# A change to a kernel

A Trainium2 kernel in Tile. Each change is traced through the code before it is run; then its result is given, and at the end why.

## The inputs

From the reference program:

~~~python
kernel_name = 'mk_xattn_seq_d4_seqx_r4_b829f0'
~~~

The reference program's inputs, by name, type and shape:

~~~text
x: float32 [8, 100, 512]
ctx_2048: float32 [8, 361, 512]
mask_Bx1xSxS2_ff0: float32 [8, 1, 100, 361]
L0_xattn_Wq: float32 [512, 512]
L0_xattn_bq: float32 [512]
L0_xattn_Wk: float32 [512, 128]
L0_xattn_bk: float32 [128]
L0_xattn_Wv: float32 [512, 128]
L0_xattn_bv: float32 [128]
L0_xattn_Wo: float32 [512, 512]
L0_xattn_bo: float32 [512]
L0_xattn_gamma: float32 [512]
L0_xattn_beta: float32 [512]
L1_xattn_ln1_w: float32 [512]
L1_xattn_ln1_b: float32 [512]
L1_xattn_ln2_w: float32 [512]
L1_xattn_ln2_b: float32 [512]
L1_xattn_maa_x: float32 [512]
L1_xattn_maa_w: float32 [512]
L1_xattn_maa_k: float32 [512]
L1_xattn_maa_v: float32 [512]
L1_xattn_maa_r: float32 [512]
L1_xattn_maa_g: float32 [512]
L1_xattn_maa_w1: float32 [512, 160]
L1_xattn_maa_w2: float32 [5, 32, 512]
L1_xattn_time_decay: float32 [512]
L1_xattn_decay_w1: float32 [512, 64]
L1_xattn_decay_w2: float32 [64, 512]
L1_xattn_faaaa: float32 [32, 16, 1]
L1_xattn_Wr: float32 [512, 512]
L1_xattn_Wk: float32 [512, 512]
L1_xattn_Wv: float32 [512, 512]
L1_xattn_Wg: float32 [512, 512]
L1_xattn_Wo: float32 [512, 512]
L1_xattn_gn_w: float32 [512]
L1_xattn_gn_b: float32 [512]
L1_xattn_fmaa_k: float32 [512]
L1_xattn_fmaa_r: float32 [512]
L1_xattn_fWk: float32 [512, 512]
L1_xattn_fWr: float32 [512, 512]
L1_xattn_fWv: float32 [512, 512]
L2_xattn_w_q: float32 [512, 512]
L2_xattn_w_k: float32 [512, 512]
L2_xattn_w_v: float32 [512, 512]
L2_xattn_w_o: float32 [512, 512]
L2_xattn_alpha: float32 []
L3_xattn_ln1_scale: float32 [512]
L3_xattn_ln1_offset: float32 [512]
L3_xattn_wq1: float32 [512, 2048]
L3_xattn_bq1: float32 [2048]
L3_xattn_wk1: float32 [512, 2048]
L3_xattn_bk1: float32 [2048]
L3_xattn_wv1: float32 [512, 2048]
L3_xattn_bv1: float32 [2048]
L3_xattn_wo1: float32 [2048, 512]
L3_xattn_bo1: float32 [512]
L3_xattn_bias_k1: float32 [1, 1, 16, 128]
L3_xattn_bias_v1: float32 [1, 1, 16, 128]
L3_xattn_ln2_scale: float32 [512]
L3_xattn_ln2_offset: float32 [512]
L3_xattn_wq2: float32 [512, 2048]
L3_xattn_bq2: float32 [2048]
L3_xattn_wk2: float32 [512, 2048]
L3_xattn_bk2: float32 [2048]
L3_xattn_wv2: float32 [512, 2048]
L3_xattn_bv2: float32 [2048]
L3_xattn_wo2: float32 [2048, 512]
L3_xattn_bo2: float32 [512]
L3_xattn_bias_k2: float32 [1, 1, 16, 128]
L3_xattn_bias_v2: float32 [1, 1, 16, 128]
L3_xattn_ln_mlp_scale: float32 [512]
L3_xattn_ln_mlp_offset: float32 [512]
L3_xattn_w_fc1: float32 [512, 2048]
L3_xattn_b_fc1: float32 [2048]
L3_xattn_w_fc2: float32 [2048, 512]
L3_xattn_b_fc2: float32 [512]
~~~

## The kernel

This version passes the check below. Parts that the changes do not touch are left out, as marked.

~~~python
from contextlib import ExitStack
import numpy as np
import concourse.bass as bass
import concourse.tile as tile
from concourse import mybir
from concourse._compat import with_exitstack
from concourse.masks import make_identity
F32 = mybir.dt.float32
AF = mybir.ActivationFunctionType
ALU = mybir.AluOpType
AX = mybir.AxisListType
PSUM = bass.MemoryType.PSUM
P = 128
B, L, C, S = 8, 100, 512, 361
T = B * L
NC = C // P
HB = B // 2
HT = HB * L
BLK = ((0, 128), (128, 128), (256, S - 256))
KB = 121
FLT_MAX = 3.4028234663852886e38
PV = [
# ... lines 23 to 33 left out
PV_AT, PV_N = {}, 0
# ... lines 35 to 37 left out
RV = [
# ... lines 39 to 41 left out
RV_AT, RV_N = {}, 0
# ... lines 43 to 46 left out
def kernel_body(ctx: ExitStack, tc: tile.TileContext, d: dict, out: bass.AP):
    nc = tc.nc
    const = ctx.enter_context(tc.tile_pool(name="const", bufs=1))
    xpool = ctx.enter_context(tc.tile_pool(name="xres", bufs=1))
    ident = const.tile([P, P], F32, tag="ident", name="ident")
    make_identity(nc, ident)
    pv = const.tile([P, PV_N], F32, tag="pv", name="pv")
    nc.sync.dma_start(out=pv, in_=d["pvec"])
    eps6 = const.tile([P, 1], F32, tag="eps6", name="eps6")
    nc.vector.memset(eps6, 1e-6)
    eps5 = const.tile([P, 1], F32, tag="eps5", name="eps5")
    nc.vector.memset(eps5, 1e-5)
    alpha = const.tile([P, 1], F32, tag="alpha", name="alpha")
    mv = const.tile([L, B, 2], F32, tag="mv", name="mv")
    rstd = const.tile([L, B], F32, tag="rstd", name="rstd")
    def col(name, c):
        at = PV_AT[name] + c
        return pv[:, at : at + 1]
    def row_bcast(dst, name, parts, lo=0, n=None):
        at, size = RV_AT[name]
        n = size if n is None else n
        nc.sync.dma_start(out=dst, in_=d["rvec"][0:1, at + lo : at + lo + n].to_broadcast([parts, n]))
    row_bcast(alpha, "L2_xattn_alpha", P)
    x = [xpool.tile([L, C], F32, tag=f"x{b}", name=f"x{b}") for b in range(B)]
    def load(pool, name, k, n, tag, lo=None):
        t = pool.tile([P, k, n], F32, tag=tag, name=tag)
        src = d[name] if lo is None else d[name][:, lo : lo + n]
        nc.sync.dma_start(out=t, in_=src.rearrange("(c p) n -> p c n", p=P))
        return t
    def mm_sum(dst, pairs):
        for i, (lt, r) in enumerate(pairs):
            nc.tensor.matmul(dst, lhsT=lt, rhs=r, start=(i == 0), stop=(i == len(pairs) - 1))
    def stats(pool, b, into=None):
        st = pool.tile([L, 6], F32, tag="bnst", name="bnst")
        nc.vector.bn_stats(st, x[b])
        nc.vector.bn_aggr((mv if into is None else into)[:, b, :], st)
    def finish_stats(eps):
        nc.scalar.activation(rstd, mv[:, :, 1], AF.Sqrt, bias=eps[:L], scale=1.0)
        nc.vector.reciprocal(rstd, rstd)
    def normalized(dst, b):
        nc.vector.tensor_scalar(
            dst, x[b], mv[:, b, 0:1], rstd[:, b : b + 1], ALU.subtract, ALU.mult
        )
    def to_channels(dst, rows, psum, tag, scale=None, offset=None):
        for h in range(2):
            tiles = [rows(b) for b in range(h * HB, (h + 1) * HB)]
            for c in range(NC):
                pt = psum.tile([P, 512], F32, tag=tag, name="pt")
                for i, t in enumerate(tiles):
                    nc.tensor.transpose(pt[:, i * L : (i + 1) * L], t[:, c * P : (c + 1) * P], ident[:L, :L])
                o = dst[:, c, h * HT : (h + 1) * HT]
                if scale is None:
                    nc.scalar.copy(o, pt[:, :HT])
                else:
                    nc.scalar.activation(o, pt[:, :HT], AF.Identity, scale=col(scale, c), bias=col(offset, c))
    def layer_norm_half(dst, h, pool, psum, tag, scale, offset, bufs=2):
# ... lines 103 to 108 left out
        for i, b in enumerate(bs):
            t = pool.tile([L, C], F32, tag="xhat", name="xhat", bufs=bufs)
            normalized(t, b)
            pt = psum.tile([P, 512], F32, tag=tag, name="pt")
# ... lines 113 to 119 left out
    def layer_norm_channels(dst, pool, psum, tag, scale, offset):
        for b in range(B):
            stats(pool, b)
        finish_stats(eps5)
        def rows(b):
            t = pool.tile([L, C], F32, tag="xhat", name="xhat", bufs=4)
            normalized(t, b)
            return t
        to_channels(dst, rows, psum, tag, scale, offset)
    def transpose_probs(psum, pool, pr, n2):
        pt = psum.tile([P, 512], F32, tag="tp", name="pt")
        for k, n in enumerate((128, 128, n2)):
            nc.tensor.transpose(pt[:n, k * L : (k + 1) * L], pr[:, k * 128 : k * 128 + n], ident[:L, :L])
        at = pool.tile([P, 3, L], F32, tag="probT", name="probT")
        nc.vector.tensor_copy(at[:, 0:2, :].rearrange("p k l -> p (k l)"), pt[:, : 2 * L])
        nc.scalar.copy(at[:n2, 2, :], pt[:n2, 2 * L : 3 * L])
        return at
    NH = 16
    prep = ctx.enter_context(tc.tile_pool(name="prep", bufs=1))
    def prepare(layer, tmp):
        wx = prep.tile([P, NC, NH], F32, tag=f"wx{layer}", name="wx")
        for h in range(NH):
            wq = tmp.tile([P, NC, P], F32, tag="wqx", name="wqx")
            nc.sync.dma_start(out=wq, in_=d[f"L3_xattn_wq{layer}"][h])
            kb = tmp.tile([P, 2, P], F32, tag="kb", name="kb")
# ... lines 145 to 151 left out
        hv = tmp.tile([NH, 3, P], F32, tag="hv", name="hv")
# ... lines 153 to 155 left out
        ch = prep.tile([NH, 1], F32, tag=f"ch{layer}", name="ch")
        nc.vector.tensor_reduce(ch, hv[:, 0], AX.X, ALU.add)
        dv = prep.tile([P, NH], F32, tag=f"dv{layer}", name="dv")
        at, bt = PV_AT[f"L3_xattn_bias_v{layer}"], PV_AT[f"L3_xattn_bv{layer}"]
# ... lines 160 to 163 left out
    folded = ctx.enter_context(tc.tile_pool(name="folded", bufs=1, space=bass.MemoryType.DRAM))
    carry = wctx.enter_context(tc.tile_pool(name="carry", bufs=1))
    mv1 = const.tile([L, B, 2], F32, tag="mv1", name="mv1")
    rstd1 = const.tile([L, B], F32, tag="rstd1", name="rstd1")
    groups = ((0, 1, 2, 3), (4, 5, 6), (7,))
    wpool = wctx.enter_context(tc.tile_pool(name="w", bufs=4))
    with ExitStack() as es:
        p1 = es.enter_context(tc.tile_pool(name="l0_1", bufs=1))
        p2 = es.enter_context(tc.tile_pool(name="l0_2", bufs=2))
        p4 = es.enter_context(tc.tile_pool(name="l0_4", bufs=4))
        ps = es.enter_context(tc.tile_pool(name="l0_ps", bufs=2, space=PSUM))
        NPAIR, PROWS, QR = 4, 800, 115
        row_tiles = [(r, min(QR, PROWS - r)) for r in range(0, PROWS, QR)]
        HV = 17
        keys3 = (0, KB, S - KB)
        wk = load(p1, "L0_xattn_Wk", NC, P, "wk")
        qmask = p1.tile([P, 2], F32, tag="qmask", name="qmask")
        nc.sync.dma_start(out=qmask, in_=d["qmask"])
        kT = p1.tile([P, B, S], F32, tag="kT", name="kT")
        v = p1.tile([KB, B, 3, 8 * HV + 16], F32, tag="v", name="v")
        nc.gpsimd.memset(v, 1.0)
        qb = p1.tile([P, 4, 2], F32, tag="qb", name="qb")
# ... lines 186 to 190 left out
        def evict0(o, i):
            turn0[0] += 1
            if turn0[0] % 2:
                nc.scalar.copy(o, i)
            else:
                nc.vector.tensor_copy(o, i)
        def keys_values(b):
            cx = p2.tile([P, NC, S], F32, tag="cx", name="cx")
# ... lines 199 to 202 left out
            if b == 0:
                wq = load(wpool, "L0_xattn_Wq", NC, C, "w")
                xT = carry.tile([P, NC, T], F32, tag="xa", name="xT")
                nc.sync.dma_start(out=xT, in_=d["xT"].rearrange("(c p) t -> p c t", p=P))
                wv = load(p1, "L0_xattn_Wv", NC, P, "wv")
                bv = p1.tile([P, P], F32, tag="bv", name="bv")
                row_bcast(bv, "L0_xattn_bv", P)
            if b == 1:
# ... lines 211 to 213 left out
                bo = p1.tile([L, C], F32, tag="bo", name="bo")
                row_bcast(bo, "L0_xattn_bo", L)
                gamma = p1.tile([L, C], F32, tag="gamma", name="gamma")
                row_bcast(gamma, "L0_xattn_gamma", L)
                beta = p1.tile([L, C], F32, tag="beta", name="beta")
                row_bcast(beta, "L0_xattn_beta", L)
            pk = ps.tile([P, 512], F32, tag="av", name="pk")
# ... lines 221 to 223 left out
            pw = ps.tile([P, 512], F32, tag="av", name="pw")
# ... lines 225 to 234 left out
        def queries(b, qz):
            for g in range(4):
                if g == 2:
                    yield
                pq = ps.tile([P, 512], F32, tag="av", name="pq")
# ... lines 240 to 250 left out
        def masks(b):
            tiles = []
            for r0, n in row_tiles:
                mk = p2.tile([QR, S], F32, tag="mask", name="mask", bufs=6)
# ... lines 255 to 263 left out
        def scores(b, t, qz):
            r0, n = row_tiles[t]
            banks = []
            for p in range(NPAIR):
                ch = slice(32 * p, 32 * p + 32)
                sc = ps.tile([P, 512], F32, tag="sc", name="sc", bufs=4)
# ... lines 270 to 276 left out
        def softmaxed(t, sc, mk):
            n = row_tiles[t][1]
            pr = p4.tile([QR, S], F32, tag="pr", name="pr", bufs=6)
            nm = p4.tile([QR, 1], F32, tag="nm", name="nm", bufs=6)
            nc.vector.tensor_tensor_reduce(
                out=pr[:n], in0=sc[:n, :S], in1=mk[t][:n], scale=-1.0, scalar=FLT_MAX,
                op0=ALU.add, op1=ALU.min, accum_out=nm[:n],
            )
            nc.scalar.activation(pr[:n], pr[:n], AF.Exp, bias=nm[:n], scale=-1.0)
            return pr
        def turned(t, p, pr, at):
            r0, n = row_tiles[t]
            pt = ps.tile([P, 512], F32, tag="tp", name="pt")
            for k, lo in enumerate(keys3):
                nc.tensor.transpose(pt[:KB, k * n : (k + 1) * n], pr[:n, lo : lo + KB], ident[:n, :n])
            turn0[0] = p
            evict0(at[:, :, r0 : r0 + n], pt[:KB, : 3 * n].rearrange("p (k r) -> p k r", r=n))
        def finish(bs):
            cols = slice(bs[0], bs[-1] + 1)
            nc.scalar.activation(rstd[:, cols], mv[:, cols, 1], AF.Sqrt, bias=eps6[:L], scale=1.0)
            nc.vector.reciprocal(rstd[:, cols], rstd[:, cols])
            for b in bs:
                yield
                nc.vector.scalar_tensor_tensor(x[b], x[b], mv[:, b, 0:1], gamma, ALU.subtract, ALU.mult)
                nc.vector.scalar_tensor_tensor(x[b], x[b], rstd[:, b : b + 1], beta, ALU.mult, ALU.add)
                stats(p2, b, mv1)
            nc.scalar.activation(rstd1[:, cols], mv1[:, cols, 1], AF.Sqrt, bias=eps5[:L], scale=1.0)
            nc.vector.reciprocal(rstd1[:, cols], rstd1[:, cols])
        def values(b, par, ats, y):
            av = ps.tile([P, 512], F32, tag="av", name="av")
# ... lines 307 to 313 left out
            ac = p2.tile([P, HT], F32, tag="ac", name="ac", bufs=1)
            evict0(ac, av[:, :HT])
            yield
            pt = ps.tile([P, 512], F32, tag="av", name="pty")
# ... lines 318 to 320 left out
            rs = p2.tile([L, 4, NPAIR], F32, tag="rs", name="rs")
# ... lines 322 to 329 left out
            pt = ps.tile([P, 512], F32, tag="av", name="pty")
            for c in range(NC):
                nc.tensor.transpose(pt[:, c * L : (c + 1) * L], y[:, c * P : (c + 1) * P], ident[:L, :L])
            yT = p2.tile([P, NC, L], F32, tag="yT", name="yT", bufs=1)
            nc.scalar.copy(yT.rearrange("p c l -> p (c l)"), pt[:, :HT])
            yield
            po = ps.tile([P, 512], F32, tag="av", name="po")
# ... lines 337 to 344 left out
        def fold(left, right, dst):
            a, b_ = load(wpool, left, NC, C, "w"), load(wpool, right, NC, C, "w")
            for c in range(NC):
                pt = ps.tile([P, 512], F32, tag="av", name="pf")
                mm_sum(pt, [(a[:, i, c * P : (c + 1) * P], b_[:, i, :]) for i in range(NC)])
                t = p2.tile([P, C], F32, tag="fo", name="fo", bufs=1)
                nc.scalar.copy(t, pt)
                nc.sync.dma_start(out=dst[:, c, :], in_=t)
                yield
        wqk_d = folded.tile([P, NC, C], F32, tag="wqk", name="wqk_d")
        wvo_d = folded.tile([P, NC, C], F32, tag="wvo", name="wvo_d")
        folding = iter(())
        def advance():
            for g in list(steps):
                try:
                    next(g)
                except StopIteration:
                    steps.remove(g)
        def start(gen):
            steps.append(gen)
        def whole(gen):
            for _ in gen:
                pass
        def new_queries(b):
            qzs[b] = p2.tile([P, 2, 2, 4, L], F32, tag="qz", name="qz")
            return queries(b, qzs[b])
        ordered = {mybir.EngineType.PE, mybir.EngineType.DVE, mybir.EngineType.Activation}
        with tc.manual_schedule(engines=ordered):
# ... lines 373 to 375 left out
            for b in range(B):
                mk = masks(b)
                ats = [p2.tile([KB, 3, PROWS], F32, tag="at", name="at", bufs=6) for _ in range(NPAIR)]
                y = p2.tile([L, C], F32, tag="y", name="y", bufs=1)
# ... lines 380 to 408 left out
    UB, UT = 2, 2 * L
    with ExitStack() as es:
        p1 = es.enter_context(tc.tile_pool(name="l1_1", bufs=1))
        pb = es.enter_context(tc.tile_pool(name="l1_2", bufs=2))
        ps = es.enter_context(tc.tile_pool(name="l1_ps", bufs=3, space=PSUM))
        def const_tile(name, shape, src=None):
            t = p1.tile(shape, F32, tag=name, name=name)
            nc.sync.dma_start(out=t, in_=d[name] if src is None else src)
            return t
        wts = {j: load(wpool, f"L1_xattn_W{j}", NC, C, "w") for j in "kv"}
# ... lines 419 to 422 left out
        dw1 = load(p1, "L1_xattn_decay_w1", NC, 64, "dw1")
        dw2 = const_tile("dw2", [64, C], d["L1_xattn_decay_w2"])
# ... lines 425 to 431 left out
        wfk = load(p1, "L1_xattn_fWk", NC, C, "wfk")
        wfr = load(p1, "L1_xattn_fWr", NC, C, "wfr")
        wfv = load(p1, "L1_xattn_fWv", NC, C, "wfv")
        xa = carry.tile([P, NC, T], F32, tag="xa", name="xa")
        def bank(name="pm"):
            return ps.tile([P, 512], F32, tag="m", name=name)
        def four(name="four"):
            return ps.tile([P, 4, 512], F32, tag="sp", name=name, bufs=1)
        def two(t):
            return t[:, : 2 * UT].rearrange("p (c t) -> p c t", c=2)
        def wide(name, bufs=5):
            return pb.tile([P, NC, UT], F32, tag="mix", name=name, bufs=bufs)
        def split(t):
            return t.rearrange("p c (b l) -> p c b l", l=L)
        def normed(u, means, rs, scale, offset):
            us = slice(u * UT, (u + 1) * UT)
            pair = [bank("pn") for _ in range(2)]
            for i in range(UB):
                b = u * UB + i
                t = carry.tile([L, C], F32, tag="xhat", name="xhat", bufs=2)
                nc.vector.tensor_scalar(t, x[b], means[:, b, 0:1], rs[:, b : b + 1], ALU.subtract, ALU.mult)
                for c in range(NC):
                    at = (c % 2) * UT + i * L
                    nc.tensor.transpose(pair[c // 2][:, at : at + L], t[:, c * P : (c + 1) * P], ident[:L, :L])
            for c in range(NC):
                nc.scalar.activation(
                    xa[:, c, us], two(pair[c // 2])[:, c % 2], AF.Identity, scale=col(scale, c), bias=col(offset, c)
                )
            return xa[:, :, us]
        def shifted(u, xu, which):
            sx = pb.tile([P, NC, UT], F32, tag="sx", name="sx")
            s4, d4 = split(xu), split(sx)
            nc.gpsimd.tensor_tensor(d4[:, :, :, 1:L], s4[:, :, :, 0 : L - 1], s4[:, :, :, 1:L], ALU.subtract)
            nc.gpsimd.tensor_tensor(
                d4[:, :, :, 0], first[:, which, :, u * UB : (u + 1) * UB], s4[:, :, :, 0], ALU.subtract
            )
            return sx
        def mixed_by(sx, xu, name):
            m = wide("mix")
            for c in range(NC):
                nc.vector.scalar_tensor_tensor(m[:, c], sx[:, c], col(name, c), xu[:, c], ALU.mult, ALU.add)
            return m
        def through(w, m, evict_to):
            for h in range(2):
                pp = bank("pp")
                for i in range(2):
                    c = 2 * h + i
                    mm_sum(two(pp)[:, i], [(w[:, k, c * P : (c + 1) * P], m[:, k]) for k in range(NC)])
                evict_to(slice(2 * h, 2 * h + 2), two(pp))
        def prescan(u):
            xu = normed(u, mv1, rstd1, "L1_xattn_ln1_w", "L1_xattn_ln1_b")
            sx = shifted(u, xu, 1)
            m = mixed_by(sx, xu, "L1_xattn_maa_x")
            pt = bank("pt")
            for lo, n in ((0, 128), (128, 32)):
                at = lo // 128 * UT
                mm_sum(pt[:n, at : at + UT], [(w1[:, c, lo : lo + n], m[:, c]) for c in range(NC)])
            ta = pb.tile([P, UT], F32, tag="ta", name="ta")
            tb = pb.tile([32, UT], F32, tag="tb", name="tb")
            nc.scalar.activation(ta, pt[:, :UT], AF.Tanh)
            nc.scalar.activation(tb, pt[:32, UT : 2 * UT], AF.Tanh)
            mixes = {j: wide("mix") for j in "wkvr"}
            for h in range(2):
                pm = four("pm")
                for i in range(2):
                    for j in range(4):
# ... lines 498 to 502 left out
                for j, which in enumerate("wkvr"):
                    for i in range(2):
                        c = 2 * h + i
                        nc.vector.scalar_tensor_tensor(
                            mixes[which][:, c], pm[:, j, i * UT : (i + 1) * UT],
                            col(f"L1_xattn_maa_{which}", c), sx[:, c], ALU.add, ALU.mult,
                        )
            for which in "wkvr":
                nc.gpsimd.tensor_tensor(mixes[which], mixes[which], xu, ALU.add)
            wT = pb.tile([P, NC, UB, L], F32, tag="wT", name="wT")
            nc.gpsimd.memset(wT[:, :, :, 0:1], 0.0)
            pd = bank("pd")
            mm_sum(pd[:64, :UT], [(dw1[:, c], mixes["w"][:, c]) for c in range(NC)])
            dt = pb.tile([64, UT], F32, tag="dt", name="dt", bufs=1)
            nc.scalar.activation(dt, pd[:64, :UT], AF.Tanh)
            e = wide("e")
            for h in range(2):
                pw = bank("pw")
                for i in range(2):
                    c = 2 * h + i
                    nc.tensor.matmul(
                        two(pw)[:, i], lhsT=dw2[:, c * P : (c + 1) * P], rhs=dt, start=True, stop=True
                    )
                for i in range(2):
                    c = 2 * h + i
                    nc.scalar.activation(
                        e[:, c], two(pw)[:, i], AF.Exp, bias=col("L1_xattn_time_decay", c), scale=1.0
                    )
            nc.scalar.activation(wT[:, :, :, 1:L], split(e)[:, :, :, 0 : L - 1], AF.Exp, scale=-1.0)
            out = {"w": wT}
            for which in "vkr":
                t = pb.tile([P, NC, UT], F32, tag=which, name=which)
                through(wts[which], mixes[which], lambda cs, pp: nc.scalar.copy(t[:, cs], pp))
                out[which] = t
            mg = wide("mix")
            for h in range(2):
                pm = bank("pmg")
# ... lines 540 to 549 left out
            nc.gpsimd.tensor_tensor(mg, mg, xu, ALU.add)
            g = pb.tile([P, NC, UT], F32, tag="g", name="g", bufs=1)
            through(wts["g"], mg, lambda cs, pp: nc.scalar.activation(g[:, cs], pp, AF.Silu))
            out["g"] = g
            return out
        def scan(u, r, k, v, w, g):
            y = pb.tile([P, NC, UT], F32, tag="y", name="y", bufs=1)
            pvar = None
            for c in range(NC):
                i2 = c % 2
                kb = k[:, c].rearrange("p (b l) -> p b l", l=L)
                wd = pb.tile([P, 4, UT], F32, tag="wd", name="wd", bufs=1)
# ... lines 562 to 564 left out
                if i2 == 0:
                    py = ps.tile([P, 512], F32, tag="py", name="py", bufs=1)
                for i in range(4):
# ... lines 568 to 573 left out
                    a = pb.tile([P, 4, UB, L], F32, tag="a", name="a")
# ... lines 575 to 581 left out
                    st = pb.tile([P, 4, UT], F32, tag="st", name="st")
# ... lines 583 to 592 left out
                if i2 == 0:
                    pu = bank("pu")
                ruk = pb.tile([P, UT], F32, tag="ruk", name="ruk")
# ... lines 596 to 599 left out
                if i2 == 0:
                    continue
                cs = slice(c - 1, c + 1)
                nc.vector.tensor_tensor(y[:, cs], two(pu), v[:, cs], ALU.mult)
                nc.vector.tensor_tensor(y[:, cs], two(py), y[:, cs], ALU.add)
                pg = bank("pg")
                for i in range(2):
                    nc.tensor.matmul(two(pg)[:, i], lhsT=heads[:, 1], rhs=y[:, c - 1 + i], start=True, stop=True)
                nc.vector.tensor_tensor(y[:, cs], y[:, cs], two(pg), ALU.subtract)
                sq = pb.tile([P, 2, UT], F32, tag="sq", name="sq", bufs=1)
                nc.scalar.activation(sq, y[:, cs], AF.Square)
                if c == 1:
                    pvar = bank("pvar")
                for i in range(2):
                    at = 32 * (c - 1 + i)
                    nc.tensor.matmul(pvar[at : at + 32, :UT], lhsT=pick8, rhs=sq[:, i], start=True, stop=True)
            sd = pb.tile([P, UT], F32, tag="sd", name="sd", bufs=1)
            nc.scalar.activation(sd, pvar[:, :UT], AF.Sqrt, bias=eps5, scale=1.0)
            nc.vector.reciprocal(sd, sd)
            rs = four("rs")
            for c in range(NC):
# ... lines 621 to 629 left out
            return y
        def after(u, y):
            bs = range(u * UB, (u + 1) * UB)
            for i, b in enumerate(bs):
                po = bank("po")
                mm_sum(po[:L, :], [(y[:, c, i * L : (i + 1) * L], wo1[:, c, :]) for c in range(NC)])
                nc.vector.tensor_tensor(x[b], po[:L, :], x[b], ALU.add)
                stats(pb, b)
            cols = slice(u * UB, (u + 1) * UB)
            nc.scalar.activation(rstd[:, cols], mv[:, cols, 1], AF.Sqrt, bias=eps5[:L], scale=1.0)
            nc.vector.reciprocal(rstd[:, cols], rstd[:, cols])
            xu = normed(u, mv, rstd, "L1_xattn_ln2_w", "L1_xattn_ln2_b")
            sx = shifted(u, xu, 0)
            xk = mixed_by(sx, xu, "L1_xattn_fmaa_k")
            xr = mixed_by(sx, xu, "L1_xattn_fmaa_r")
            kk = wide("kk")
            through(wfk, xk, lambda cs, pp: nc.scalar.activation(kk[:, cs], pp, AF.Relu))
            nc.gpsimd.tensor_tensor(kk, kk, kk, ALU.mult)
            for i, b in enumerate(bs):
                ts_ = slice(i * L, (i + 1) * L)
                pr = bank("pr")
                mm_sum(pr[:L, :], [(xr[:, c, ts_], wfr[:, c, :]) for c in range(NC)])
                rr = pb.tile([L, C], F32, tag="rr", name="rr", bufs=1)
                nc.scalar.activation(rr, pr[:L, :], AF.Sigmoid)
                pf = bank("pf")
                mm_sum(pf[:L, :], [(kk[:, c, ts_], wfv[:, c, :]) for c in range(NC)])
                nc.vector.tensor_tensor(rr, pf[:L, :], rr, ALU.mult)
                nc.gpsimd.tensor_tensor(x[b], x[b], rr, ALU.add)
        for u in range(B // UB):
            after(u, scan(u, **prescan(u)))
    with ExitStack() as es:
        p1 = es.enter_context(tc.tile_pool(name="l2_1", bufs=1))
        p2 = es.enter_context(tc.tile_pool(name="l2_2", bufs=2))
        p4 = es.enter_context(tc.tile_pool(name="l2_4", bufs=4))
        ps = es.enter_context(tc.tile_pool(name="l2_ps", bufs=2, space=PSUM))
        wqk = wpool.tile([P, NC, C], F32, tag="w", name="w")
        nc.sync.dma_start(out=wqk, in_=wqk_d)
        wvo = wpool.tile([P, NC, C], F32, tag="w", name="w")
        nc.sync.dma_start(out=wvo, in_=wvo_d)
        xT = p1.tile([P, NC, T], F32, tag="xT", name="xT")
        qk = p1.tile([P, NC, T], F32, tag="qk", name="qk")
        zT = p1.tile([P, NC, T], F32, tag="zT", name="zT")
        to_channels(xT, lambda b: x[b], ps, "tp")
        def through(dst, src, w, scale, hh=(0, 1)):
            for h in hh:
                hs = slice(h * HT, (h + 1) * HT)
                for c in range(NC):
                    pp = ps.tile([P, 512], F32, tag="mm", name="pp")
                    mm_sum(pp[:, :HT], [(w[:, i, c * P : (c + 1) * P], src[:, i, hs]) for i in range(NC)])
                    nc.scalar.activation(dst[:, c, hs], pp[:, :HT], AF.Copy, scale=scale)
        added[1] = prepare(1, p1)
        through(qk, xT, wqk, 1.0 / float(np.sqrt(np.float32(C))))
        def scores(b):
            cx = p2.tile([P, NC, S], F32, tag="cx", name="cx")
            nc.sync.dma_start(
                out=cx, in_=d["ctxT"][:, b * S : (b + 1) * S].rearrange("(c p) s -> p c s", p=P)
            )
            cr = p2.tile([P, 3, C], F32, tag="cr", name="cr", bufs=3)
            nc.sync.dma_start(out=cr[:, 0:2, :], in_=d["ctx_2048"][b, 0:256].rearrange("(k p) n -> p k n", p=P))
            nc.sync.dma_start(out=cr[: S - 256, 2, :], in_=d["ctx_2048"][b, 256:S])
            sc = ps.tile([P, 512], F32, tag="sc", name="sc")
            mm_sum(sc[:L, :S], [(qk[:, c, b * L : (b + 1) * L], cx[:, c, :]) for c in range(NC)])
            return softmax(sc, S, p4) + (cr,)
        def softmax(sc, n, pool):
            nm = pool.tile([L, 1], F32, tag="nm", name="nm")
            nc.vector.tensor_reduce(nm, sc[:L, :n], AX.X, ALU.max, negate=True)
            pr = pool.tile([L, n], F32, tag="pr", name="pr")
            ss = pool.tile([L, 1], F32, tag="ss", name="ss")
            nc.scalar.activation(pr, sc[:L, :n], AF.Exp, bias=nm, scale=1.0, accum_out=ss)
            nc.vector.reciprocal(ss, ss)
            nc.vector.tensor_scalar(pr, pr, ss, None, ALU.mult)
            return (pr,)
        def mixed(b, pr, cr):
            at = transpose_probs(ps, p4, pr, BLK[2][1])
            pz = ps.tile([P, 512], F32, tag="mm", name="pz")
            for c in range(NC):
                mm_sum(
                    pz[:, c * L : (c + 1) * L],
                    [(cr[:n, k, c * P : (c + 1) * P], at[:n, k, :]) for k, (_, n) in enumerate(BLK)],
                )
            nc.scalar.copy(
                zT[:, :, b * L : (b + 1) * L], pz[:, :HT].rearrange("p (c l) -> p c l", l=L)
            )
        def outputs(h):
            for b in range(h * HB, (h + 1) * HB):
                po = ps.tile([P, 512], F32, tag="mm", name="po")
                mm_sum(po[:L, :], [(zT[:, c, b * L : (b + 1) * L], wvo[:, c, :]) for c in range(NC)])
                nc.vector.scalar_tensor_tensor(x[b], po[:L, :], alpha[:L], x[b], ALU.mult, ALU.add)
        before = None
# ... lines 719 to 728 left out
    ROWS = NH * L
    TR = 124
    tiles_of_rows = [(r, min(TR, ROWS - r)) for r in range(0, ROWS, TR)]
    NT = len(tiles_of_rows)
    blocks = (range(0, 3), range(3, 6), range(6, 9), range(9, 13))
    qscale = 1.0 / float(np.sqrt(np.float32(P)))
    with ExitStack() as es:
        big = es.enter_context(tc.tile_pool(name="l3_big", bufs=1))
        p2 = es.enter_context(tc.tile_pool(name="l3_2", bufs=2))
        p4 = es.enter_context(tc.tile_pool(name="l3_4", bufs=3))
        one = es.enter_context(tc.tile_pool(name="l3_1", bufs=1))
        pw = es.enter_context(tc.tile_pool(name="l3_w", bufs=4))
        ps = es.enter_context(tc.tile_pool(name="l3_ps", bufs=2, space=PSUM))
        dram = es.enter_context(tc.tile_pool(name="l3_dram", bufs=2, space=bass.MemoryType.DRAM))
        qz = big.tile([P, HB, NC, ROWS], F32, tag="qz", name="qz")
        probs = [big.tile([P, 3 * KB], F32, tag=f"pr{i}", name=f"pr{i}") for i in range(3)]
# ... lines 745 to 747 left out
        def evict(o, i):
            turn[0] += 1
            if turn[0] % 2:
                nc.scalar.copy(o, i)
            else:
                nc.vector.tensor_copy(o, i)
        def head_tile(name, layer, h, tag, shape):
            t = pw.tile(shape, F32, tag=tag, name=tag)
            nc.sync.dma_start(out=t, in_=d[f"L3_xattn_{name}{layer}"][h])
            return t
        def added_scores(hT, wx, ch):
            pe = ps.tile([P, 512], F32, tag="sc", name="pe")
            mm_sum(pe[:NH, :HT], [(wx[:, c, :], hT[:, c, :]) for c in range(NC)])
            eT = p2.tile([NH, HT], F32, tag="q", name="eT", bufs=3)
            nc.vector.tensor_scalar(eT, pe[:NH, :HT], ch, qscale, ALU.add, ALU.mult)
            ed = dram.tile([HB, ROWS], F32, tag="ed", name="ed")
# ... lines 764 to 766 left out
            er = p2.tile([NT * HB, TR], F32, tag="er", name="er", bufs=1)
# ... lines 768 to 772 left out
            pt = ps.tile([P, 512], F32, tag="sc", name="pt")
            nc.tensor.transpose(pt[:TR, : NT * HB], er, ident[: NT * HB, : NT * HB])
            ep = p2.tile([TR, NT * HB], F32, tag="ep", name="ep", bufs=1)
            nc.vector.tensor_copy(ep, pt[:TR, : NT * HB])
            return ep
        def project_queries(layer, hT, added):
            ep, ahead = None, None
            def through_keys(h, q, wk):
                for c in range(NC):
                    pk = ps.tile([P, 512], F32, tag=("mm", "sc")[c % 2], name="pk", bufs=2)
                    nc.tensor.matmul(pk[:, :HT], lhsT=wk[:, c * P : (c + 1) * P], rhs=q, start=True, stop=True)
                    evict(qz[:, :, c, h * L : (h + 1) * L], pk[:, :HT].rearrange("p (b l) -> p b l", l=L))
            for h in range(NH):
                wq = head_tile("wq", layer, h, "wa", [P, NC, P])
                wk = head_tile("wk", layer, h, "wb", [P, C])
                pq = ps.tile([P, 512], F32, tag="z", name="pq", bufs=2)
                mm_sum(pq[:, :HT], [(wq[:, c, :], hT[:, c, :]) for c in range(NC)])
                q = p2.tile([P, HT], F32, tag="q", name="q", bufs=3)
# ... lines 791 to 800 left out
        def attend(b, i, ep, pd):
            cT = p2.tile([P, NC, S], F32, tag="cT", name="cT")
            nc.sync.dma_start(out=cT, in_=d["ctxTb"][b])
            cr = p2.tile([KB, 3, C], F32, tag="cr", name="cr")
            nc.sync.dma_start(out=cr, in_=d["ctxR"][b])
            for block in blocks:
                r0 = tiles_of_rows[block[0]][0]
                n = sum(tiles_of_rows[t][1] for t in block)
                at = p2.tile([KB, 3, 484], F32, tag="at", name="at")
                for t in block:
                    lo, r = tiles_of_rows[t]
                    sc = ps.tile([P, 512], F32, tag="sc", name="sc")
# ... lines 813 to 815 left out
                    nm = p4.tile([P, 1], F32, tag="nm", name="nm")
                    nc.vector.tensor_reduce(nm[:r], sc[:r, : S + 1], AX.X, ALU.max, negate=True)
                    pr = probs[(i * NT + t) % 3]
                    ss = p4.tile([P, 1], F32, tag="ss", name="ss")
# ... lines 820 to 824 left out
                    pt = ps.tile([P, 512], F32, tag="tp", name="pt")
# ... lines 826 to 833 left out
                for c in range(NC):
                    pz = ps.tile([P, 512], F32, tag="z", name="pz")
# ... lines 836 to 843 left out
        def project_outputs(layer, half, pd, dv):
            oT = big.tile([P, NC, HT], F32, tag="oT", name="oT")
            heads, wos = [], []
            for h in range(NH):
                wv = head_tile("wv", layer, h, "wa", [P, NC, P])
                wos.append(head_tile("wo", layer, h, "wb", [P, C]))
                u = p2.tile([P, HB, L], F32, tag="u", name="u")
# ... lines 851 to 856 left out
                pa = ps.tile([P, 512], F32, tag="mm", name="pa", bufs=2)
                mm_sum(pa[:, :HT], [(wv[:, c, :], qz[:, :, c, h * L : (h + 1) * L]) for c in range(NC)])
                aT = p2.tile([P, HT], F32, tag="aT", name="aT", bufs=3)
                nc.vector.tensor_tensor(aT, pa[:, :HT], u.rearrange("p b l -> p (b l)"), ALU.add)
                heads.append(aT)
                if h % 2 == 1:
                    for c in range(NC):
                        po = ps.tile([P, 512], F32, tag="mm", name="po", bufs=2)
# ... lines 865 to 874 left out
            for i in range(HB):
                b = half * HB + i
                pt = ps.tile([P, 512], F32, tag="tp", name="pt")
# ... lines 878 to 880 left out
        def normalize(layer, half):
            hT = one.tile([P, NC, HT], F32, tag="hT", name="hT")
            layer_norm_half(hT, half, p2, ps, "tp", f"L3_xattn_ln{layer}_scale", f"L3_xattn_ln{layer}_offset")
            return hT
        steps = [(layer, half) for layer in (1, 2) for half in range(2)]
        hT = normalize(*steps[0])
        for n, (layer, half) in enumerate(steps):
# ... lines 888 to 891 left out
            pd = dram.tile([HB, ROWS], F32, tag="pd", name="pd")
# ... lines 893 to 897 left out
    FF = 2048
    with ExitStack() as es:
        p1 = es.enter_context(tc.tile_pool(name="mlp_1", bufs=1))
        p2 = es.enter_context(tc.tile_pool(name="mlp_2", bufs=2))
        p4 = es.enter_context(tc.tile_pool(name="mlp_4", bufs=4))
        ps = es.enter_context(tc.tile_pool(name="mlp_ps", bufs=4, space=PSUM))
        w1 = [load(p1, "L3_xattn_w_fc1", NC, C, f"fc1_{i}", lo=i * C) for i in range(FF // C)]
        w2 = p1.tile([P, FF // P, C], F32, tag="fc2", name="fc2")
        nc.sync.dma_start(out=w2, in_=d["L3_xattn_w_fc2"].rearrange("(c p) n -> p c n", p=P))
        b2 = p1.tile([L, C], F32, tag="b2", name="b2")
        row_bcast(b2, "L3_xattn_b_fc2", L)
        hT = p1.tile([P, NC, T], F32, tag="hT", name="hT")
# ... lines 910 to 912 left out
        for h in range(2):
            hs = slice(h * HT, (h + 1) * HT)
            gT = p2.tile([P, FF // P, HT], F32, tag="gT", name="gT")
            for f in range(FF // P):
                i, lo = f // NC, (f % NC) * P
                pp = ps.tile([P, 512], F32, tag="a", name="pp")
                mm_sum(pp[:, :HT], [(w1[i][:, c, lo : lo + P], hT[:, c, hs]) for c in range(NC)])
                nc.scalar.activation(gT[:, f, :], pp[:, :HT], AF.Gelu, bias=col("L3_xattn_b_fc1", f), scale=1.0)
            for b in range(h * HB, (h + 1) * HB):
                lo = (b - h * HB) * L
                po = ps.tile([P, 512], F32, tag="b", name="po")
# ... lines 924 to 936 left out
    def by_group(w):
        return w.reshape(-1, 8, 4, 16).transpose(0, 2, 1, 3).reshape(-1, C)
# ... lines 939 to 947 left out
        rows = [a[f"L3_xattn_{n}{i}"].reshape(16, P) for n in ("bias_k", "bk", "bq")]
# ... lines 949 to 955 left out
    def by_key(w):
        return w.reshape(-1, NC, 8, 16).transpose(0, 1, 3, 2).reshape(-1, C)
# ... lines 958 to 987 left out
def kernel(**inputs):
# ... lines 989 to 992 left out
    for name, arr in _layouts(inputs).items():
        arrays[f"in_{name}"] = arr
        aps[name] = nc.dram_tensor(f"in_{name}", arr.shape, mybir.dt.from_np(arr.dtype), kind="ExternalInput").ap()
    out = nc.dram_tensor("out_0", (B, L, C), F32, kind="ExternalOutput").ap()
# ... lines 997 to 1001 left out
~~~

## The check

Each version is built for the chip and then run in the instruction-level simulator with its race detector on. The run must end, and the outputs must be finite and agree with the reference within bounds. A version can fail by a data race, a semaphore race, a deadlock, NaN or inf, wrong values, a read of memory that it has not written, or a refusal by the build. The simulator fills memory that was never written with NaN and refuses most reads of bytes that still belong to an earlier tile. Tile gives a tile its slot at its first write; tiles of one tag take their slots in the order in which the code first writes them, while other ready work may be reordered; a deadlock over slots is found when the kernel is built.

## Change 1, to the kernel above

~~~diff
--- before.py
+++ after.py
@@ -407,6 +407,7 @@
             while steps:
                 advance()
     UB, UT = 2, 2 * L
+    L1_ORDERED = {mybir.EngineType.PE}
     with ExitStack() as es:
         p1 = es.enter_context(tc.tile_pool(name="l1_1", bufs=1))
         pb = es.enter_context(tc.tile_pool(name="l1_2", bufs=2))
@@ -432,9 +433,8 @@
         wfk = load(p1, "L1_xattn_fWk", NC, C, "wfk")
         wfr = load(p1, "L1_xattn_fWr", NC, C, "wfr")
         wfv = load(p1, "L1_xattn_fWv", NC, C, "wfv")
-        xa = carry.tile([P, NC, T], F32, tag="xa", name="xa")
-        def bank(name="pm"):
-            return ps.tile([P, 512], F32, tag="m", name=name)
+        def bank(name="pm", tag="m", bufs=2):
+            return ps.tile([P, 512], F32, tag=tag, name=name, bufs=bufs)
         def four(name="four"):
             return ps.tile([P, 4, 512], F32, tag="sp", name=name, bufs=1)
         def two(t):
@@ -443,8 +443,9 @@
             return pb.tile([P, NC, UT], F32, tag="mix", name=name, bufs=bufs)
         def split(t):
             return t.rearrange("p c (b l) -> p c b l", l=L)
-        def normed(u, means, rs, scale, offset):
-            us = slice(u * UT, (u + 1) * UT)
+        def normed(u, means, rs, scale, offset, out):
+            xu = pb.tile([P, NC, UT], F32, tag="xu", name="xu", bufs=3)
+            out.append(xu)
             pair = [bank("pn") for _ in range(2)]
             for i in range(UB):
                 b = u * UB + i
@@ -455,9 +456,9 @@
                     nc.tensor.transpose(pair[c // 2][:, at : at + L], t[:, c * P : (c + 1) * P], ident[:L, :L])
             for c in range(NC):
                 nc.scalar.activation(
-                    xa[:, c, us], two(pair[c // 2])[:, c % 2], AF.Identity, scale=col(scale, c), bias=col(offset, c)
-                )
-            return xa[:, :, us]
+                    xu[:, c], two(pair[c // 2])[:, c % 2], AF.Identity, scale=col(scale, c), bias=col(offset, c)
+                )
+            yield
         def shifted(u, xu, which):
             sx = pb.tile([P, NC, UT], F32, tag="sx", name="sx")
             s4, d4 = split(xu), split(sx)
@@ -466,11 +467,9 @@
                 d4[:, :, :, 0], first[:, which, :, u * UB : (u + 1) * UB], s4[:, :, :, 0], ALU.subtract
             )
             return sx
-        def mixed_by(sx, xu, name):
-            m = wide("mix")
+        def mixed_by(m, sx, xu, name):
             for c in range(NC):
                 nc.vector.scalar_tensor_tensor(m[:, c], sx[:, c], col(name, c), xu[:, c], ALU.mult, ALU.add)
-            return m
         def through(w, m, evict_to):
             for h in range(2):
                 pp = bank("pp")
@@ -478,18 +477,25 @@
                     c = 2 * h + i
                     mm_sum(two(pp)[:, i], [(w[:, k, c * P : (c + 1) * P], m[:, k]) for k in range(NC)])
                 evict_to(slice(2 * h, 2 * h + 2), two(pp))
-        def prescan(u):
-            xu = normed(u, mv1, rstd1, "L1_xattn_ln1_w", "L1_xattn_ln1_b")
+                yield
+        def prescan(u, out):
+            got = []
+            yield from normed(u, mv1, rstd1, "L1_xattn_ln1_w", "L1_xattn_ln1_b", got)
+            xu = got[0]
             sx = shifted(u, xu, 1)
-            m = mixed_by(sx, xu, "L1_xattn_maa_x")
+            yield
+            m = wide("mix")
+            mixed_by(m, sx, xu, "L1_xattn_maa_x")
+            yield
             pt = bank("pt")
             for lo, n in ((0, 128), (128, 32)):
                 at = lo // 128 * UT
                 mm_sum(pt[:n, at : at + UT], [(w1[:, c, lo : lo + n], m[:, c]) for c in range(NC)])
-            ta = pb.tile([P, UT], F32, tag="ta", name="ta")
-            tb = pb.tile([32, UT], F32, tag="tb", name="tb")
+            ta = pb.tile([P, UT], F32, tag="ta", name="ta", bufs=1)
+            tb = pb.tile([32, UT], F32, tag="tb", name="tb", bufs=1)
             nc.scalar.activation(ta, pt[:, :UT], AF.Tanh)
             nc.scalar.activation(tb, pt[:32, UT : 2 * UT], AF.Tanh)
+            yield
             mixes = {j: wide("mix") for j in "wkvr"}
             for h in range(2):
                 pm = four("pm")
@@ -507,33 +513,9 @@
                             mixes[which][:, c], pm[:, j, i * UT : (i + 1) * UT],
                             col(f"L1_xattn_maa_{which}", c), sx[:, c], ALU.add, ALU.mult,
                         )
+                yield
             for which in "wkvr":
                 nc.gpsimd.tensor_tensor(mixes[which], mixes[which], xu, ALU.add)
-            wT = pb.tile([P, NC, UB, L], F32, tag="wT", name="wT")
-            nc.gpsimd.memset(wT[:, :, :, 0:1], 0.0)
-            pd = bank("pd")
-            mm_sum(pd[:64, :UT], [(dw1[:, c], mixes["w"][:, c]) for c in range(NC)])
-            dt = pb.tile([64, UT], F32, tag="dt", name="dt", bufs=1)
-            nc.scalar.activation(dt, pd[:64, :UT], AF.Tanh)
-            e = wide("e")
-            for h in range(2):
-                pw = bank("pw")
-                for i in range(2):
-                    c = 2 * h + i
-                    nc.tensor.matmul(
-                        two(pw)[:, i], lhsT=dw2[:, c * P : (c + 1) * P], rhs=dt, start=True, stop=True
-                    )
-                for i in range(2):
-                    c = 2 * h + i
-                    nc.scalar.activation(
-                        e[:, c], two(pw)[:, i], AF.Exp, bias=col("L1_xattn_time_decay", c), scale=1.0
-                    )
-            nc.scalar.activation(wT[:, :, :, 1:L], split(e)[:, :, :, 0 : L - 1], AF.Exp, scale=-1.0)
-            out = {"w": wT}
-            for which in "vkr":
-                t = pb.tile([P, NC, UT], F32, tag=which, name=which)
-                through(wts[which], mixes[which], lambda cs, pp: nc.scalar.copy(t[:, cs], pp))
-                out[which] = t
             mg = wide("mix")
             for h in range(2):
                 pm = bank("pmg")
@@ -547,13 +529,42 @@
                     nc.vector.scalar_tensor_tensor(
                         mg[:, c], two(pm)[:, i], col("L1_xattn_maa_g", c), sx[:, c], ALU.add, ALU.mult
                     )
+            yield
+            wT = pb.tile([P, NC, UB, L], F32, tag="wT", name="wT")
+            nc.gpsimd.memset(wT[:, :, :, 0:1], 0.0)
             nc.gpsimd.tensor_tensor(mg, mg, xu, ALU.add)
-            g = pb.tile([P, NC, UT], F32, tag="g", name="g", bufs=1)
-            through(wts["g"], mg, lambda cs, pp: nc.scalar.activation(g[:, cs], pp, AF.Silu))
+            pd = bank("pd")
+            mm_sum(pd[:64, :UT], [(dw1[:, c], mixes["w"][:, c]) for c in range(NC)])
+            dt = pb.tile([64, UT], F32, tag="dt", name="dt", bufs=1)
+            nc.scalar.activation(dt, pd[:64, :UT], AF.Tanh)
+            yield
+            out.update(w=wT)
+            for which in "vkr":
+                t = pb.tile([P, NC, UT], F32, tag=which, name=which)
+                yield from through(wts[which], mixes[which], lambda cs, pp: nc.scalar.copy(t[:, cs], pp))
+                out[which] = t
+            for h in range(2):
+                pw = bank("pw")
+                for i in range(2):
+                    c = 2 * h + i
+                    nc.tensor.matmul(
+                        two(pw)[:, i], lhsT=dw2[:, c * P : (c + 1) * P], rhs=dt, start=True, stop=True
+                    )
+                for i in range(2):
+                    c = 2 * h + i
+                    nc.scalar.activation(
+                        two(pw)[:, i], two(pw)[:, i], AF.Exp, bias=col("L1_xattn_time_decay", c), scale=1.0
+                    )
+                nc.scalar.activation(
+                    wT[:, 2 * h : 2 * h + 2, :, 1:L], split(two(pw))[:, :, :, 0 : L - 1], AF.Exp, scale=-1.0
+                )
+                yield
+            g = pb.tile([P, NC, UT], F32, tag="g", name="g", bufs=2)
             out["g"] = g
-            return out
-        def scan(u, r, k, v, w, g):
-            y = pb.tile([P, NC, UT], F32, tag="y", name="y", bufs=1)
+            yield from through(wts["g"], mg, lambda cs, pp: nc.scalar.activation(g[:, cs], pp, AF.Silu))
+        def scan(u, out, r, k, v, w, g):
+            y = pb.tile([P, NC, UT], F32, tag="y", name="y", bufs=2)
+            out.update(y=y, g=g)
             pvar = None
             for c in range(NC):
                 i2 = c % 2
@@ -590,32 +601,39 @@
                             two(py)[32 * q : 32 * q + 32, i2], lhsT=gather[:, i], rhs=st[:, q],
                             start=(i == 0), stop=(i == 3),
                         )
+                    if i < 3:
+                        yield
                 if i2 == 0:
-                    pu = bank("pu")
+                    pu = bank("pu", "n", 1)
                 ruk = pb.tile([P, UT], F32, tag="ruk", name="ruk")
                 nc.vector.scalar_tensor_tensor(
                     ruk, r[:, c], col("L1_xattn_faaaa", c), k[:, c], ALU.mult, ALU.mult
                 )
                 nc.tensor.matmul(two(pu)[:, i2], lhsT=heads[:, 0], rhs=ruk, start=True, stop=True)
                 if i2 == 0:
+                    yield
                     continue
                 cs = slice(c - 1, c + 1)
                 nc.vector.tensor_tensor(y[:, cs], two(pu), v[:, cs], ALU.mult)
                 nc.vector.tensor_tensor(y[:, cs], two(py), y[:, cs], ALU.add)
-                pg = bank("pg")
+                pg = bank("pg", "n", 1)
                 for i in range(2):
                     nc.tensor.matmul(two(pg)[:, i], lhsT=heads[:, 1], rhs=y[:, c - 1 + i], start=True, stop=True)
                 nc.vector.tensor_tensor(y[:, cs], y[:, cs], two(pg), ALU.subtract)
                 sq = pb.tile([P, 2, UT], F32, tag="sq", name="sq", bufs=1)
                 nc.scalar.activation(sq, y[:, cs], AF.Square)
                 if c == 1:
-                    pvar = bank("pvar")
+                    pvar = bank("pvar", "n", 1)
                 for i in range(2):
                     at = 32 * (c - 1 + i)
                     nc.tensor.matmul(pvar[at : at + 32, :UT], lhsT=pick8, rhs=sq[:, i], start=True, stop=True)
+                if c == 1:
+                    yield
             sd = pb.tile([P, UT], F32, tag="sd", name="sd", bufs=1)
             nc.scalar.activation(sd, pvar[:, :UT], AF.Sqrt, bias=eps5, scale=1.0)
             nc.vector.reciprocal(sd, sd)
+            out.update(sd=sd)
+        def after(u, y, g, sd):
             rs = four("rs")
             for c in range(NC):
                 qs = slice(32 * c, 32 * c + 32)
@@ -627,23 +645,28 @@
                 nc.vector.scalar_tensor_tensor(
                     y[:, c], y[:, c], col("L1_xattn_gn_b", c), g[:, c], ALU.add, ALU.mult
                 )
-            return y
-        def after(u, y):
+            yield
             bs = range(u * UB, (u + 1) * UB)
             for i, b in enumerate(bs):
                 po = bank("po")
                 mm_sum(po[:L, :], [(y[:, c, i * L : (i + 1) * L], wo1[:, c, :]) for c in range(NC)])
                 nc.vector.tensor_tensor(x[b], po[:L, :], x[b], ALU.add)
                 stats(pb, b)
+                yield
             cols = slice(u * UB, (u + 1) * UB)
             nc.scalar.activation(rstd[:, cols], mv[:, cols, 1], AF.Sqrt, bias=eps5[:L], scale=1.0)
             nc.vector.reciprocal(rstd[:, cols], rstd[:, cols])
-            xu = normed(u, mv, rstd, "L1_xattn_ln2_w", "L1_xattn_ln2_b")
+            yield
+            got = []
+            yield from normed(u, mv, rstd, "L1_xattn_ln2_w", "L1_xattn_ln2_b", got)
+            xu = got[0]
             sx = shifted(u, xu, 0)
-            xk = mixed_by(sx, xu, "L1_xattn_fmaa_k")
-            xr = mixed_by(sx, xu, "L1_xattn_fmaa_r")
-            kk = wide("kk")
-            through(wfk, xk, lambda cs, pp: nc.scalar.activation(kk[:, cs], pp, AF.Relu))
+            yield
+            xk, xr, kk = y, sx, xu
+            mixed_by(xk, sx, xu, "L1_xattn_fmaa_k")
+            mixed_by(xr, sx, xu, "L1_xattn_fmaa_r")
+            yield
+            yield from through(wfk, xk, lambda cs, pp: nc.scalar.activation(kk[:, cs], pp, AF.Relu))
             nc.gpsimd.tensor_tensor(kk, kk, kk, ALU.mult)
             for i, b in enumerate(bs):
                 ts_ = slice(i * L, (i + 1) * L)
@@ -651,12 +674,41 @@
                 mm_sum(pr[:L, :], [(xr[:, c, ts_], wfr[:, c, :]) for c in range(NC)])
                 rr = pb.tile([L, C], F32, tag="rr", name="rr", bufs=1)
                 nc.scalar.activation(rr, pr[:L, :], AF.Sigmoid)
+                yield
                 pf = bank("pf")
                 mm_sum(pf[:L, :], [(kk[:, c, ts_], wfv[:, c, :]) for c in range(NC)])
                 nc.vector.tensor_tensor(rr, pf[:L, :], rr, ALU.mult)
                 nc.gpsimd.tensor_tensor(x[b], x[b], rr, ALU.add)
-        for u in range(B // UB):
-            after(u, scan(u, **prescan(u)))
+                if i == 0:
+                    yield
+        NU, STEPS = B // UB, 16
+        ready, done = [{} for _ in range(NU)], [{} for _ in range(NU)]
+        with tc.manual_schedule(engines=L1_ORDERED):
+            for _ in prescan(0, ready[0]):
+                pass
+            for u in range(NU + 1):
+                others = []
+                if u + 1 < NU:
+                    others.append((prescan(u + 1, ready[u + 1]), 21))
+                if u > 0:
+                    others.append((after(u - 1, **done[u - 1]), 15))
+                if u == NU:
+                    for gen, _ in others:
+                        for _ in gen:
+                            pass
+                    break
+                s, counts = 0, [0] * len(others)
+                for _ in scan(u, done[u], **ready[u]):
+                    s += 1
+                    for j, (gen, n) in enumerate(others):
+                        while counts[j] * STEPS < s * n:
+                            counts[j] += 1
+                            next(gen, None)
+                for j, (gen, n) in enumerate(others):
+                    k = counts[j]
+                    for _ in gen:
+                        k += 1
+                    assert k <= n + 2, (k, n)
     with ExitStack() as es:
         p1 = es.enter_context(tc.tile_pool(name="l2_1", bufs=1))
         p2 = es.enter_context(tc.tile_pool(name="l2_2", bufs=2))
~~~

### Trace

1. The hunks in order.
 - `L1_ORDERED = {PE}` names the engine for a manual schedule.
 - `xa` goes. `bank` takes tag and bufs: `m` with 2 slots by default. `normed` writes a new `xu` tile (3 slots) and yields.
 - `mixed_by` takes its destination. `through` and `prescan` become generators. `ta` and `tb` drop to one slot.
 - The `e` tile goes, with both Exp passes now through bank `pw`. `g` and `y` have two slots.
 - `scan` becomes a generator. `pu`, `pg`, `pvar` move to tag `n`, one slot. `sd` passes on to `after`.
 - `after` reuses `y`, `sx`, `xu` as `xk`, `xr`, `kk`. The driver interleaves the generators.

2. PSUM space. Each [P, 512] fp32 tile is 2048 bytes per partition, one bank. Before: `m` 3, `sp` 4, `py` 1, making 8. After: `m` 2, `n` 1, `sp` 4, `py` 1, again 8. The PSUM total fits.

3. SBUF space. A [P, 4, 200] fp32 tile is 3200 bytes per partition. `xu` adds 9600, `g` and `y` 3200 each, while one slot each of `ta` and `tb` returns 800. That is 14400 more; the `xa` slot remains in `carry` because layer 0 uses that tag for `xT`. The whole total cannot be formed, since lines are left out in the layer-1 setup.

4. Does every driver argument exist when a generator starts? `prescan` fills `w`, `v`, `k`, `r`, `g`, matching `scan(u, out, r, k, v, w, g)`. `scan` fills `y`, `g` and, at its end, `sd`, matching `after(u, y, g, sd)`; `done[u - 1]` is unpacked only in the next trip. `t` in the copy lambda is rebound only after its `yield from` has finished. These names close.

5. Do the counts satisfy the assert? From the printed yields, `scan` has 3 per c, 12 in all, plus one each at c=0, 1, 2: 15. At s=15, `prescan` is advanced ceil(15*21/16)=20 times, against 18 printed yields; the limit is 23. `after` is advanced ceil(225/16)=15 times against 12 yields, limit 17. Unless left-out lines add many yields, the assert holds.

6. Are the reused operands safe? `mixed_by(xk, sx, xu, ...)` writes `y` after the `wo1` matmuls have read it. The `xr` call then writes `sx` over its own input, element by element at the same address. Relu writes `xu` as `kk` after both mixes read it. Those are tracked tile accesses, which Tile orders.

7. Is the Exp in place in PSUM legal? `two(pw)` is fp32, and the Trainium skill's PSUM page gives ScalarE reads and 4-byte writes there. `wT` columns 1 to L-1 are written per half, column 0 by `memset`, so the bytes `scan` reads as `w` are all written.

8. Can tags `m`, `mix`, `sp` circulate? `normed` takes two `m` banks and finishes with both before its yield. `through` uses one bank at a time, evicted before its yield. `rs` in `after` and the printed uses of `pm` each complete within one step. `mix` holds `m`, then four mixes and `mg`: `m` is finished once `pt` has been formed, so five slots suffice. No hold across another user of the same tag appears.

9. Now tag `n`, one slot, through `scan`. c=0: `pu = bank("pu", "n", 1)`; the `ruk` matmul is its first write and takes the slot. c=1: the second `ruk` matmul, then `y[:, cs] = two(pu) * v` reads it last. `pg = bank("pg", "n", 1)` then takes the slot after that read; its last read is the subtract into `y`. `pvar = bank("pvar", "n", 1)` follows, written at partitions 0 to 63 (at=0 and 32).

10. When does `pvar` end? The allocation is under `if c == 1:`, so at c=3 the same tile is written at 64 and 96, and after the loop `nc.scalar.activation(sd, pvar[:, :UT], AF.Sqrt, ...)` reads it. A release depends on all accessors of the tile, so the slot is not free until that Sqrt.

11. What does c=2 need? `i2 == 0`, so `pu = bank("pu", "n", 1)` is called again, and `nc.tensor.matmul(two(pu)[:, i2], lhsT=heads[:, 0], rhs=ruk, ...)` is its first write. It needs the only `n` slot, held by `pvar`.

12. Could the Sqrt run before that matmul? The Sqrt needs the c=3 `pvar` matmuls. Those read `sq`, made from `y[:, 2:4]`, made from `two(pu) * v` with this second `pu`, and through `pg` as well. So second `pu` waits for `pvar` to be released, and `pvar` waits for second `pu`. PE order in the manual schedule puts the `pu` matmul first too, but the data edges alone close the cycle.

13. Did the old code have the same cycle? There `pu`, `pg` and `pvar` shared tag `m` with three slots; `pvar` held one while two others rotated. The new single slot removes that room. No other printed line gives `pvar` a second slot, and the left-out lines of `scan` lie before `pu` in each trip and cannot shorten the read at the end.

14. Weighing. The cycle is met in u=0, c=2, and holds on any schedule. A space refusal from the 14400 added bytes cannot be excluded, but nothing printed shows it. The `n` cycle should be found as a deadlock over slots when the kernel is built; the forecast is D.

Verdict before the run: it deadlocks (chance of passing: 3 in 100).

### Result

The version deadlocked.

~~~text
DeadlockException: Deadlock detected!
Tile w_6233 (needed by I-6234, InstDMACopy from kernel.py::718) is waiting for a slot of tag 'w' (without tag= or offset=, a tile's tag is its name) of pool 'w' (bufs=4); all of that tag's slots are held by w_3777, w_3779, w_3793, w_3795.
Tile ruk_4640 (needed by I-4641, InstTensorScalarPtr from kernel.py::609) is waiting for a slot of tag 'ruk' (without tag= or offset=, a tile's tag is its name) of pool 'l1_2' (bufs=2); all of that tag's slots are held by ruk_4396, ruk_4488.
Tile a_4463 (needed by I-4464, InstTensorCopy from kernel.py::586) is waiting for a slot of tag 'a' (without tag= or offset=, a tile's tag is its name) of pool 'l1_2' (bufs=2); all of that tag's slots are held by a_4412, a_4448.
Tile wd_4505 (needed by I-4506, InstTensorCopy from kernel.py::573) is waiting for a slot of tag 'wd' (without tag= or offset=, a tile's tag is its name) of pool 'l1_2' (bufs=1); all of that tag's slots are held by wd_4405.
Tile wT_5349 (needed by I-5350, InstMemset from kernel.py::534) is waiting for a slot of tag 'wT' (without tag= or offset=, a tile's tag is its name) of pool 'l1_2' (bufs=2); all of that tag's slots are held by wT_4209, wT_4749.
Tile pu_4395 (needed by I-4398, InstMatmult from kernel.py::612) is waiting for a slot of tag 'n' of pool 'l1_ps' (bufs=1); all of that tag's slots are held by pvar_4281.
If the tiles on a line above must be live at the same time, raise bufs= for their tag or give some of them another tag.
  line 1049, in kernel: with tile.TileContext(nc) as tc:
~~~

## Trying a fix

Steps 9 to 12 found it: I-6234 and the rest aside, `pu_4395`, first written by I-4398, needs the single `n` slot held by `pvar_4281`. A repair can end `pvar` before c=2; reading each half into `sd` at once does so without another PSUM bank.

~~~diff
--- before.py
+++ after.py
@@ -624,12 +624,13 @@
                 nc.scalar.activation(sq, y[:, cs], AF.Square)
                 if c == 1:
-                    pvar = bank("pvar", "n", 1)
+                    sd = pb.tile([P, UT], F32, tag="sd", name="sd", bufs=1)
+                pvar = bank("pvar", "n", 1)
                 for i in range(2):
                     at = 32 * (c - 1 + i)
                     nc.tensor.matmul(pvar[at : at + 32, :UT], lhsT=pick8, rhs=sq[:, i], start=True, stop=True)
+                vs = slice(32 * (c - 1), 32 * (c + 1))
+                nc.scalar.activation(sd[vs], pvar[vs, :UT], AF.Sqrt, bias=eps5[vs], scale=1.0)
                 if c == 1:
                     yield
-            sd = pb.tile([P, UT], F32, tag="sd", name="sd", bufs=1)
-            nc.scalar.activation(sd, pvar[:, :UT], AF.Sqrt, bias=eps5, scale=1.0)
             nc.vector.reciprocal(sd, sd)
             out.update(sd=sd)
~~~

Each `pvar` now ends at its own Sqrt, on partitions 0 to 63 or 64 to 127, before the next `pu`. PSUM stays at 8 banks and SBUF is unchanged. `sd` is first written at c=1, but `after(u - 1)` is advanced at s=1, in c=0, so its read of the one `sd` slot comes earlier in the code. The main risk is another fault in the interleaving or left-out lines that the deadlock hid; none is visible. Chance of passing: 83 in 100.

The patched version passed the check.

The run confirms that ending `pvar` before the second `pu` removes the deadlock and that the check finds no second fault behind it; it was not run on a chip. For the check, the patch cures the fault. It gives up one Sqrt over all partitions, and the c=2 `pu` waits for the first half's. A second `sq` slot, with `pvar` first written by both `pick8` pairs after the loop, would break the same cycle, but it takes 1600 more bytes per partition of SBUF and was not run. That `after` reads `sd` early rests on left-out lines.

## Why change 1 failed

A slot is free only after its holder's last accessor, so a tile whose last read depends on a later tile of the same single-slot tag can never be released. The rule comes from the Tile rules; the message shows only the holder and the waiter. Before the change, `pvar` lived just as long, but on tag `m` with three slots, which left two for the tiles that rotated.

On a chip. The build stops while the instructions are being ordered, so no program exists and nothing reaches a chip.

The trace in hindsight. Steps 9 to 12 decided it and hold: they follow the single slot of tag `n` round the whole cycle, and step 13 names the three slots that had protected it. Recounted and right: 8 banks in step 2, 14400 bytes in step 3, and 15 `scan` yields with 20 and 15 advances in step 5.

Steps 3, 5, 7 and 8 rest partly on left-out lines of `prescan`, `scan`, `after` or the layer-1 setup. Step 3's space doubt is settled by the patched version, which passed with the same SBUF tags and slot counts.

To carry over. When tiles move to a tag with fewer slots, list each tile's first write and last read across loop trips; a tile made in one trip and read after the loop holds its slot against every later tile of that tag that its last read depends on.
